# A change to a kernel

A Trainium2 kernel in Tile. Each change is traced through the code before it is run; then its result is given, and at the end why.

## The reference

~~~python
import numpy as np
import jax
import jax.numpy as jnp
def _softmax(x, axis=-1):
    return jax.nn.softmax(x, axis=axis)
def _gelu(x):
    return jax.nn.gelu(x, approximate=True)
def _silu(x):
    return jax.nn.silu(x)
def _sigmoid(x):
    return jax.nn.sigmoid(x)
def _layernorm(x, axis=-1, eps=1e-05):
    m = jnp.mean(x, axis=axis, keepdims=True)
    v = jnp.var(x, axis=axis, keepdims=True)
    return (x - m) / jnp.sqrt(v + eps)
def _scatter_add(tgt, idx, src, axis=0):
    return tgt.at[idx].add(src)
def _segment_sum(src, seg, n):
    return jax.ops.segment_sum(src, seg, n)
kernel_name = 'mk_cond_seq_d1_seqx_r2_8b4419'
def setup_inputs(seed: int=0):
    np.random.seed(seed)
    _w = jnp.asarray
    def _rec_inputs():
        import jax
        import jax.numpy as jnp
        _rk = jax.random.key(seed)
        x = -0.0003929 + 0.9999 * jax.random.normal(jax.random.fold_in(_rk, 1), (4, 1024, 512), jnp.float32)
        _lenS = 1024 - jax.random.randint(jax.random.fold_in(_rk, 7), (4,), 0, max(1, 1024 // 4) + 1, jnp.int32)
        _lenS2 = 1024 - jax.random.randint(jax.random.fold_in(_rk, 8), (4,), 0, max(1, 1024 // 4) + 1, jnp.int32)
        cond_256 = -0.0209273 + 1.04763 * jax.random.normal(jax.random.fold_in(_rk, 11), (4, 128), jnp.float32)
        return (x, cond_256)
    x, cond_256 = _rec_inputs()
    def _L0_cond_setup():
        import jax, jax.numpy as jnp
        import numpy as np
        EPS = 1e-06
        def act_quant(x):
            scale = 127.0 / jnp.clip(jnp.max(jnp.abs(x), axis=-1, keepdims=True), 1e-05, None)
            return jnp.clip(jnp.round(x * scale), -128.0, 127.0) / scale
        def weight_quant(w):
            scale = 1.0 / jnp.clip(jnp.mean(jnp.abs(w)), 1e-05, None)
            return jnp.clip(jnp.round(w * scale), -1.0, 1.0) / scale
        key = jax.random.key(seed)
        k0, k1, k2, k3, k4 = jax.random.split(key, 5)
        B, S, D, FF, C = (4, 2048, 512, 2048, 128)
        return {'x': jax.random.normal(k0, (B, S, D), jnp.float32), 'cond': jax.random.normal(k1, (B, C), jnp.float32), 'norm_w': jax.random.normal(k2, (D, C), jnp.float32) * 0.02, 'up_w': jax.random.normal(k3, (2 * FF, D), jnp.float32) * 0.02, 'down_w': jax.random.normal(k4, (D, FF), jnp.float32) * 0.02}
    _L0_cond_all = _L0_cond_setup()
    _L0_cond_in = {k: v for k, v in _L0_cond_all.items() if k in ('norm_w', 'up_w', 'down_w')}
    del _L0_cond_all
    return {'x': x, 'cond_256': cond_256, 'L0_cond_norm_w': _L0_cond_in['norm_w'], 'L0_cond_up_w': _L0_cond_in['up_w'], 'L0_cond_down_w': _L0_cond_in['down_w']}
def reference(x, cond_256, L0_cond_norm_w, L0_cond_up_w, L0_cond_down_w):
    import jax
    import jax.numpy as jnp
    def _L0_cond_ref(x, cond, norm_w, up_w, down_w):
        import jax, jax.numpy as jnp
        import numpy as np
        EPS = 1e-06
        def act_quant(x):
            scale = 127.0 / jnp.clip(jnp.max(jnp.abs(x), axis=-1, keepdims=True), 1e-05, None)
            return jnp.clip(jnp.round(x * scale), -128.0, 127.0) / scale
        def weight_quant(w):
            scale = 1.0 / jnp.clip(jnp.mean(jnp.abs(w)), 1e-05, None)
            return jnp.clip(jnp.round(w * scale), -1.0, 1.0) / scale
        scale = cond @ norm_w.T + 1.0
        ms = jnp.mean(x * x, axis=-1, keepdims=True)
        h = x * (scale[:, None, :] * jax.lax.rsqrt(ms + EPS))
        u = h @ up_w.T
        val, gate = jnp.split(u, 2, axis=-1)
        h = val * jax.nn.gelu(gate, approximate=False)
        hq = h + jax.lax.stop_gradient(act_quant(h) - h)
        wq = down_w + jax.lax.stop_gradient(weight_quant(down_w) - down_w)
        y = hq @ wq.T
        return y + x
    x = _L0_cond_ref(x, cond_256, L0_cond_norm_w, L0_cond_up_w, L0_cond_down_w)
    return x
_drawn_inputs = setup_inputs
def setup_inputs(seed=0):
    import zlib
    import numpy as np
    out = dict(_drawn_inputs(seed))
    spreads = {}
    factors = {}
    for name, (base, spread) in spreads.items():
        noise = np.random.default_rng([zlib.crc32(name.encode()), seed]).standard_normal(out[name].shape)
        drawn = base * np.exp(spread * noise) if base else spread * noise
        out[name] = jnp.asarray(drawn.astype(out[name].dtype))
    for name, factor in factors.items():
        out[name] = (out[name] * factor).astype(out[name].dtype)
    return out
~~~

## The kernel

This version passes the check below. Parts that the changes do not touch are left out, as marked.

~~~python
from contextlib import ExitStack
import concourse.bass as bass
import concourse.tile as tile
from concourse import bass_isa, mybir
from concourse.masks import make_identity
from concourse._compat import with_exitstack
F32 = mybir.dt.float32
F16 = mybir.dt.float16
BF16 = mybir.dt.bfloat16
F8 = mybir.dt.float8e4
I32 = mybir.dt.int32
AF = mybir.ActivationFunctionType
ALU = mybir.AluOpType
AX = mybir.AxisListType
PSUM = bass.MemoryType.PSUM
P = 128
EXPONENT = 0x7F800000
MAGIC = 1.5 * 2.0**23
EPS = 1e-6
W_UP = 2.0**12
X_UP = 2.0**8
C_ALL = 7
SX = {0: 0, 1: 1, 4: 2, 5: 3, 6: 4}
SY = {3: 0, 2: 1}
W_AT = {
# ... lines 26 to 38 left out
):
    nc = tc.nc
    PE, ACT, DVE, POOL, SP = nc.tensor, nc.scalar, nc.vector, nc.gpsimd, nc.sync
    B, S, D = x.shape
    C = cond.shape[1]
    FF = down_w.shape[1]
    TOK = 512
    HALF = D // 2
    NA = TOK // P
    NK = D // P
    NJ = FF // P
# ... lines 50 to 52 left out
    cpool = ctx.enter_context(tc.tile_pool(name="const", bufs=1))
    sm = ctx.enter_context(tc.tile_pool(name="small", bufs=2))
    wpool = ctx.enter_context(tc.tile_pool(name="work", bufs=2))
    psum = ctx.enter_context(tc.tile_pool(name="psum", bufs=2, space=PSUM))
    ident = cpool.tile([P, P], F32, name="ident")
    neghalf = cpool.tile([P, 4], F32, name="neghalf")
    DVE.memset(neghalf, -0.5)
    one = cpool.tile([P, 1], F32, name="one")
    DVE.memset(one, 1.0)
    ones = one.to_broadcast([P, P])
    R = cpool.tile([P, 2, NA * 2048], F32, name="R")
    M_AT = NA * C_ALL * HALF
    NSLOT = NJ + 2
    H = cpool.tile([P, NSLOT, 2, TOK], F32, name="H")
    wd = cpool.tile([P, 2, 4, NJ // 2, P], BF16, name="wd")
    wd8 = wd.bitcast(F8).rearrange("p c k j (o y) -> p c k j o y", y=2)
    SXY = cpool.tile([P, 2, 7, 2, HALF], F16, name="SXY")
# ... lines 70 to 82 left out
    rows_dram = tc.dram_tile([B, D], F32, name="rows_dram")
    def t_view(b):
        v = R[:, b % 2].bitcast(F16)[:, : NA * C_ALL * 2 * HALF]
        return v.rearrange("p (a c l k t) -> p a c l k t", a=NA, c=C_ALL, l=2, k=2)
    def q_view(b):
        v = R[:, b % 2].bitcast(BF16)
        return v.rearrange("p (a h j t) -> p a h j t", a=NA, h=2, j=NJ)
    def m_view(b, h):
        return R[:, b % 2, M_AT + TOK * h : M_AT + TOK * (h + 1)]
    XP = R[:, 0, 0:4096].bitcast(F16)
    XP = XP.rearrange("p (l k t) -> p l k t", l=2, k=NK)
# ... lines 94 to 96 left out
    A21 = R[:, 0, 6144 : 6144 + 768].bitcast(F16).rearrange("p (n w f) -> p n w f", n=3, w=2)
    def s_tile(g):
        if g >= NJ:
            return SXY[:, (g + 1) % 2]
        return S_more if g % 3 == 2 else SXY[:, g % 3]
    def h_slots(g, n=1):
        s = g % NSLOT
        return H[:, s : s + n]
    def pow2_floor(t):
        ti = t.bitcast(I32)
        DVE.tensor_scalar(ti, ti, EXPONENT, None, ALU.bitwise_and)
    def bank(tag, bufs, shape=None, name=None):
        return psum.tile(shape or [P, TOK], F32, name=name or tag, tag=tag, bufs=bufs)
    def po_bank(name, shape=None):
        return bank("po", 3, shape, name)
    scT = cpool.tile([P, NK, B], F32, name="scT")
    dx = cpool.tile([P, B], F32, name="dx")
    ux = cpool.tile([P, B], F32, name="ux")
# ... lines 115 to 119 left out
    def cond_load_rest():
        v = cond[1:].rearrange("b c -> (b c)").partition_broadcast(P)
        ACT.dma_start(out=cb[:, 1:].rearrange("p b c -> p (b c)"), in_=v)
    def cond_first_row():
        pc = bank("B", 1, name="pc")
        PE.matmul(pc[:, :C], ones[:1, :], cn, start=True, stop=True)
        return pc
    def cond_scale(b, rows):
        for k in range(NK):
            DVE.scalar_tensor_tensor(
                dots, nw[:, k], 1.0, rows[:, :C], ALU.mult, ALU.mult, accum_out=scT[:, k, b : b + 1]
            )
    def cond_scale_rest():
        n = B - 1
        v = H[:, 9:11].rearrange("p s h t -> p (s h t)")[:, : n * NK * C]
        v = v.rearrange("p (b k c) -> p b k c", b=n, k=NK)
        s = cb[:, 1:].rearrange("p b (o c) -> p b o c", o=1).to_broadcast([P, n, NK, C])
        w = nw.rearrange("p (o k) c -> p o k c", o=1).to_broadcast([P, n, NK, C])
        DVE.tensor_tensor(v, w, s, ALU.mult)
        DVE.tensor_reduce(scT[:, :, 1:].rearrange("p k b -> p b k"), v, AX.X, ALU.add)
    def cond_largest(b0, b1):
        v = scT[:, :, b0:b1]
        DVE.tensor_scalar(v, v, 1.0, None, ALU.add)
        mx = sm.tile([P, B], F32, name=f"mx_{b0}", tag="mx")[:, : b1 - b0]
        DVE.tensor_reduce(
            mx, v.rearrange("p k b -> p b k"), AX.X, ALU.max, apply_absolute_value=True
        )
        return mx
    def cond_over(mx, b0, b1, tag):
        pm = bank(tag, {"po": 3}.get(tag, 2), [B, P], f"pm_{b0}")[: b1 - b0]
        PE.transpose(pm, mx, ident)
        return pm
    def cond_range(pm, b0, b1):
        n = b1 - b0
        d4 = sm.tile([B, 1], F32, name=f"d4_{b0}", tag="d4")[:n]
        DVE.tensor_reduce(d4, pm, AX.X, ALU.max)
        DVE.tensor_scalar(d4, d4, 1e-30, None, ALU.max)
        pow2_floor(d4)
        dg = sm.tile([B, B], F32, name=f"dg_{b0}", tag="dg")[:n, :n]
        DVE.tensor_scalar(dg, ident[:n, :n], d4, 1.0 / X_UP, ALU.mult, ALU.mult)
        return dg
    def cond_spread(dg, b0, b1, tag):
        n = b1 - b0
        pd = bank(tag, {"po": 3}.get(tag, 2), [P, B], f"pd_{b0}")[:, :n]
        PE.matmul(pd, ones[:n, :], dg, start=True, stop=True)
        return pd
    def cond_undo(pd, b0, b1):
        DVE.reciprocal(ux[:, b0:b1], pd)
        if b0 == 0:
            DVE.tensor_scalar(scT[:, :, 0], scT[:, :, 0], ux[:, 0:1], None, ALU.mult)
        DVE.tensor_copy(dx[:, b0:b1], pd)
    def cond_rows():
        for b in range(1, B):
            SP.dma_start(out=rows_dram[b].rearrange("(k p) -> p k", p=P), in_=scT[:, :, b])
    def cond_load_scale(b):
        sc = wpool.tile([P, D], F32, name=f"sc_{b}", tag="sc", bufs=1)
        SP.dma_start(out=sc, in_=rows_dram[b].partition_broadcast(P))
        return sc
    def cond_bring(b, sc):
        DVE.tensor_scalar(sc, sc, ux[:, b : b + 1], None, ALU.mult)
    sw = cpool.tile([P, NJ, 2], F32, name="sw")
    sg0 = sm.tile([P, NJ, 2], F32, name="sg_0", tag="sg")
    up_v = up_w.rearrange("(t j p) d -> j p t d", t=2, p=P)
    W_SLOT = {1: 12, 2: 13, 0: 14}
    iv = {}
    pw = {}
    def wn(j):
        return H[:, W_SLOT[j % 3]]
    def wf(j):
        return H[:, 11 if j == 2 else 15 + j % 2].rearrange("p t (n f) -> p (t n) f", n=2)
    sf = H[:, 17].rearrange("p t (n f) -> p (t n) f", n=2)
    def w_load(j, ts=(1, 0)):
        for t in ts:
            SP.dma_start(out=wn(j)[:, t], in_=up_v[j][:, t])
    def w_largest(j, t0=0, t1=2):
        t = slice(t0, t1)
        am = sm.tile([P, 2], F32, name=f"wam_{j}_{t0}", tag="wam")[:, t]
        DVE.tensor_reduce(am, wn(j)[:, t], AX.X, ALU.max, apply_absolute_value=True)
        return am
    def w_factor(j, am, t0=0, t1=2):
        t = slice(t0, t1)
        pow2_floor(am)
        DVE.tensor_scalar(sw[:, j, t], am, 2.0**-100, 1.0 / W_UP, ALU.max, ALU.mult)
        if j not in iv:
            iv[j] = sm.tile([P, 2], F32, name=f"iv_{j}", tag="iv", bufs=3)
        DVE.reciprocal(iv[j][:, t], sw[:, j, t])
    def w_range(j, t0=0, t1=2):
        w_factor(j, w_largest(j, t0, t1), t0, t1)
    def w_gain(j):
        DVE.tensor_scalar(sg0[:, j, :], sw[:, j, :], dx[:, 0:1], None, ALU.mult)
    def w_scale(j, ts=(1, 0), eng=POOL):
        for t in ts:
            w, r = wn(j)[:, t], iv[j][:, t : t + 1]
            if eng is ACT:
                ACT.activation(w, w, AF.Copy, scale=r)
            else:
                eng.tensor_scalar(w, w, r, 1.0, ALU.mult, ALU.mult)
    def w_turn(j, banks=None, ts=(1, 0)):
        if j not in pw:
            pw[j] = banks or [po_bank(f"pw_{j}_{t}") for t in (1, 0)]
        for t in ts:
            n = 1 - t
            for k in range(NK):
                PE.transpose(
                    pw[j][n][:, k * P : (k + 1) * P], wn(j)[:, t, k * P : (k + 1) * P], ident
                )
    def a_parts(j):
        s = s_tile(j)
        return s[:, 0:2], A21[:, j % 3], s[:, 5]
    def w_high(j, ts=(1, 0)):
        gate, a21, a22 = a_parts(j)
        g, v = (p.rearrange("p (n f) -> p n f", n=2) for p in pw[j])
        if 1 in ts:
            ACT.copy(gate[:, :, 0], g)
        if 0 in ts:
            ACT.copy(a21[:, 0], v[:, 0])
            ACT.copy(a22[:, 0], v[:, 1])
    def w_low(j, ts=(1, 0)):
        gate, a21, a22 = a_parts(j)
        g, v = (p.rearrange("p (n f) -> p n f", n=2) for p in pw[j])
        if 1 in ts:
            DVE.tensor_tensor(gate[:, :, 1], g, gate[:, :, 0], ALU.subtract)
        if 0 in ts:
            DVE.tensor_tensor(a21[:, 1], v[:, 0], a21[:, 0], ALU.subtract)
            DVE.tensor_tensor(a22[:, 1], v[:, 1], a22[:, 0], ALU.subtract)
    def w_evac(j):
        for n in range(2):
            ACT.copy(wf(j)[:, 2 * n : 2 * n + 2].rearrange("p n f -> p (n f)"), pw[j][n])
    def s_sums(j):
        a11, a12, a21, a22 = (wf(j)[:, n] for n in range(4))
        POOL.tensor_tensor(sf[:, 0], a21, a22, ALU.add)
        POOL.tensor_tensor(sf[:, 2], a11, a21, ALU.subtract)
        POOL.tensor_tensor(sf[:, 1], sf[:, 0], a11, ALU.subtract)
        POOL.tensor_tensor(sf[:, 3], a12, sf[:, 1], ALU.subtract)
    def s_parts(j):
        s = s_tile(j)
        return (s[:, 2:5], sf[:, 0:3]), (s[:, 6:7], sf[:, 3:4])
    def s_high(j):
        for s, f in s_parts(j):
            ACT.copy(s[:, :, 0], f)
    def s_low(j, eng):
        for s, f in s_parts(j):
            eng.tensor_tensor(s[:, :, 1], f, s[:, :, 0], ALU.subtract)
    def s_spill(j):
        SP.dma_start(out=s_dram[j], in_=s_tile(j).rearrange("p c w f -> p (c w f)"))
    CUT = 5 * 2 * HALF
    def s_load_x(g):
        s = s_tile(g)[:, 0:5].rearrange("p c w f -> p (c w f)")
        SP.dma_start(out=s, in_=s_dram[g % NJ, :, :CUT])
    def s_load_y(g):
        s = s_tile(g)[:, 5:7].rearrange("p c w f -> p (c w f)")
        SP.dma_start(out=s, in_=s_dram[g % NJ, :, CUT:])
    wmean = cpool.tile([P, 1], F32, name="wmean")
    wsc = cpool.tile([P, 1], F32, name="wsc")
    wsum = cpool.tile([P, 2 * NK], F32, name="wsum")
    HF = FF // 2
    ND = 2 * NK
    def d_part(n):
        return R[:, 1, n * HF : (n + 1) * HF]
    def d_at(n):
        return n // 4 + 2 * (n % 2), n // 2 % 2, n % 2
    def d_load(n):
        c, u, _ = d_at(n)
        SP.dma_start(out=d_part(n), in_=down_w[c * P : (c + 1) * P, u * HF : (u + 1) * HF])
    def d_sum(n):
        jk = wpool.tile([P, HF], BF16, name=f"djk_{n}", tag="gm", bufs=1)
        ACT.activation(jk, d_part(n), AF.Abs, accum_out=wsum[:, n : n + 1])
    def d_total():
        part = sm.tile([P, 1], F32, name="wpart", bufs=1)
        DVE.tensor_reduce(part, wsum, AX.X, ALU.add)
        return part
    def d_mean(part):
        pm = po_bank("pmean", [P, 1])
        PE.matmul(pm, ones, part, start=True, stop=True)
        DVE.tensor_scalar(wmean, pm, 1.0 / (D * FF), 1e-5, ALU.mult, ALU.max)
        DVE.reciprocal(wsc, wmean)
    def d_round(n):
        dn = d_part(n)
        DVE.tensor_scalar(dn, dn, wsc, 1.0, ALU.mult, ALU.min)
        DVE.tensor_scalar(dn, dn, -1.0, MAGIC, ALU.max, ALU.add)
    tn = []
    def d_put(n):
        _, u, y = d_at(n)
        if y == 0:
            tn.append(wpool.tile([P, HF], BF16, name=f"tn_{n}", tag="v"))
        t8 = tn[-1].bitcast(F8).rearrange("p (f y) -> p f y", y=2)
        ACT.activation(t8[:, :, y], d_part(n), AF.Copy, bias=-MAGIC, saturate=False)
        if y:
            SP.dma_start_transpose(wd[:, n // 4, u], tn[-1])
    def w_block(name):
        k, y = W_AT[name]
        return wd8[:, :, k, :, :, y]
    D_SUMS = [("T1", "B12", "B11"), ("T2", "B22", "T1"), ("T3", "B22", "B12"), ("T4", "B21", "T2")]
    def d_sums(ns):
        for n, c in [(n, c) for n in ns for c in range(2)]:
            o, m, l = (w_block(name) for name in D_SUMS[n])
            DVE.tensor_tensor(o[:, c], m[:, c], l[:, c], ALU.subtract, saturate=False)
    def rsqrt(ssq, rs):
        DVE.tensor_scalar(ssq, ssq, 1.0 / D, EPS, ALU.mult, ALU.add)
        POOL.tensor_tensor(rs, ssq, neghalf[:, : rs.shape[-1]], ALU.pow)
    class Tokens:
        def __init__(self, b, a, at=None, nx_at=None):
            self.b, self.a = b, a
            if at is None:
                self.xn = wpool.tile([P, 2, D], F32, name=f"xn_{b}_{a}", tag="xn", bufs=1)
                self.xt = wpool.tile([P, 4, HALF], F32, name=f"xt_{b}_{a}", tag="xt", bufs=1)
            else:
                v = h_slots(at, 2)
                self.xn = v[:, 0]
                self.xt = v[:, 1].rearrange("p h (n d) -> p (h n) d", n=2)
            self.nx_at = nx_at
        def load(self):
            SP.dma_start(out=self.xn, in_=xv[self.b, self.a])
        def norm(self):
            b, a = self.b, self.a
            jk = self.xt.rearrange("p (h n) d -> p h (n d)", h=2)
            ssq = sm.tile([P, 2], F32, name=f"ssq_{b}_{a}", tag="ssq")
            self.rs = sm.tile([P, 2], F32, name=f"rs_{b}_{a}", tag="rs")
# ... lines 338 to 353 left out
        def sums(self):
            xn, xt = self.xn, self.xt
            b11, b21 = xn[:, 0, :HALF], xn[:, 0, HALF:]
            b12, b22 = xn[:, 1, :HALF], xn[:, 1, HALF:]
            POOL.tensor_tensor(xt[:, 3], b22, b12, ALU.subtract)
            POOL.tensor_tensor(xt[:, 1], b12, b11, ALU.subtract)
            POOL.tensor_tensor(xt[:, 2], xt[:, 3], b11, ALU.add)
            POOL.tensor_tensor(xt[:, 0], b21, xt[:, 2], ALU.subtract)
        def parts(self):
            nx = self.nx
            return [
                (nx[:, 0:2], self.xn[:, 0].rearrange("p (c d) -> p c d", c=2)),
                (nx[:, 2:3], self.xn[:, 1:2, HALF:]),
                (nx[:, 3:7], self.xt),
            ]
        def high(self):
            if self.nx_at is None:
                self.nx = wpool.tile(
                    [P, C_ALL, 2, HALF], F16, name=f"nx_{self.b}_{self.a}", tag="nx", bufs=1
                )
            else:
                v = h_slots(self.nx_at, 2).bitcast(F16).rearrange("p s h t -> p (s h t)")
                self.nx = v[:, : C_ALL * 2 * HALF].rearrange(
                    "p (c l d) -> p c l d", c=C_ALL, l=2
                )
            for n, f in self.parts():
                ACT.copy(n[:, :, 0], f)
        def low(self, eng):
            for n, f in self.parts():
                eng.tensor_tensor(n[:, :, 1], f, n[:, :, 0], ALU.subtract)
        def turn(self):
            SP.dma_start_transpose(
                t_view(self.b)[:, self.a].rearrange("p c l k t -> p (c l k) t"),
                self.nx.rearrange("p c l d -> p (c l d)"),
            )
    TERMS = [(w, 1 - w, k) for w in (1, 0) for k in range(2)] + [(0, 0, k) for k in range(2)]
    def product(c, g, ps, start, stop):
        s = s_tile(g)[:, SX[c] if c in SX else 5 + SY[c]]
        s = s.rearrange("p w (k f) -> p w k f", k=2)
        tv = t_view(g // NJ)
        o = ps.rearrange("p (a t) -> p a t", t=P)
        for n, (w, l, k) in enumerate(TERMS):
            PE.matmul(
                o, s[:, w, k, :], tv[:, :, c, l, k, :],
                start=start and n == 0, stop=stop and n == len(TERMS) - 1,
                skip_group_check=True,
            )
    def plain(j, t, h, ps):
        gate, a21, a22 = a_parts(j)
        a = [gate[:, 0], gate[:, 1]] if t else [a21, a22]
        a = [v.rearrange("p w (k f) -> p w k f", k=2) for v in a]
        terms = [(w, 1 - w, k) for k in range(NK) for w in (1, 0)]
        high = [(0, 0, k) for k in range(NK)]
        terms = high + terms if j < 2 else terms + high
        for n, (w, l, k) in enumerate(terms):
            PE.matmul(
                ps, a[k // 2][:, w, k % 2, :], XP[:, l, k, h * TOK : (h + 1) * TOK],
                start=n == 0, stop=n == len(terms) - 1,
            )
    sg = {0: sg0}
    def gains(b):
        sg[b] = sm.tile([P, NJ, 2], F32, name=f"sg_{b}", tag="sg")
        DVE.tensor_scalar(sg[b], sw, dx[:, b : b + 1], None, ALU.mult)
    def gain(g, t):
        return sg[g // NJ][:, g % NJ, t : t + 1]
    def h_half(g, h):
        return h_slots(g)[:, 0, h]
    def nothing():
        pass
    def plain_half(j, h, between=nothing):
        pg = bank(*(("A", 2) if h or j == 1 else ("B", 1)), name=f"pg_{j}_{h}")
        plain(j, 1, h, pg)
        t1 = wpool.tile([P, TOK], F32, name=f"g_{j}_{h}", tag="t1")
        ACT.activation(t1, pg, AF.Gelu, scale=gain(j, 1))
        between()
        pv = bank("E", 2, name=f"pv_{j}_{h}")
        plain(j, 0, h, pv)
        DVE.scalar_tensor_tensor(h_half(j, h), pv, gain(j, 0), t1, ALU.mult, ALU.mult)
    def plain_first(between):
# ... lines 433 to 438 left out
        for n, (t, w, l, k) in enumerate(order):
            if n in between:
                between[n]()
            a = [gate[:, 0], gate[:, 1]] if t else [a21, a22]
            a = a[k // 2].rearrange("p w (k f) -> p w k f", k=2)
            PE.matmul(
                ps[t], a[:, w, k % 2, :], XP[:, l, k, :TOK],
                start=w + l + k == 0, stop=l == 1 and k == NK - 1,
            )
        t1 = wpool.tile([P, TOK], F32, name="g_0_0", tag="t1")
# ... lines 449 to 451 left out
    def slot(
        g, x=nothing, y=nothing, z=nothing, early=nothing, mid=(nothing,) * 3, late=nothing
    ):
        up = g < B * NJ
        prev = live.pop(g - 1, None)
        def first_value():
            product(5, g, cur["A"], False, True)
            cur["t2"] = wpool.tile([P, TOK], F32, name=f"t2_{g}", tag="t2")
            ACT.copy(cur["t2"], cur["A"])
        early()
        if up:
            cur = live[g] = {}
            cur["A"] = bank("A", 2, name=f"A_{g}")
            product(0, g, cur["A"], True, True)
            pb = bank("B", 1, name=f"B_{g}")
            ACT.copy(pb, cur["A"])
            cur["E"] = bank("E", 2, name=f"E_{g}")
            product(4, g, cur["E"], True, True)
            cur["v"] = wpool.tile([P, TOK], F32, name=f"v_{g}", tag="v")
            ACT.copy(cur["v"], cur["E"])
            if not prev:
                first_value()
            product(1, g, pb, False, True)
            cur["t1"] = wpool.tile([P, TOK], F32, name=f"t1_{g}", tag="t1")
            ACT.activation(cur["t1"], pb, AF.Gelu, scale=gain(g, 1))
        if prev:
            product(3, g - 1, prev["A"], False, True)
            DVE.scalar_tensor_tensor(
                h_half(g - 1, 0), prev["A"], gain(g - 1, 0), prev["t1"], ALU.mult, ALU.mult
            )
        x()
        if up and prev:
            first_value()
        mid[0]()
        y()
        if prev:
            product(2, g - 1, prev["E"], False, True)
            DVE.tensor_tensor(prev["t2"], prev["E"], prev["t2"], ALU.add)
        mid[1]()
        if prev:
            ACT.activation(prev["t2"], prev["t2"], AF.Gelu, scale=gain(g - 1, 1))
        if up:
            product(6, g, cur["A"], False, True)
            DVE.tensor_tensor(cur["v"], cur["A"], cur["v"], ALU.add)
        mid[2]()
        if prev:
            DVE.scalar_tensor_tensor(
# ... lines 499 to 502 left out
    def pair_max(b, i, h):
        v = h_slots(b * NJ + 2 * i, 2)[:, :, h].rearrange("p j t -> p t j")
        m = m_view(b, h)
        if i == 0:
            return [lambda: DVE.tensor_reduce(m, v, AX.X, ALU.max, apply_absolute_value=True)]
        gm = []
        def largest():
            gm.append(wpool.tile([P, TOK], F32, name=f"gm_{b}_{i}_{h}", tag="gm", bufs=1))
            DVE.tensor_reduce(gm[0], v, AX.X, ALU.max, apply_absolute_value=True)
        return [largest, lambda: DVE.tensor_tensor(m, m, gm[0], ALU.max)]
    ready = sm.tile([P, 1], F32, name="ready", bufs=1)
    DVE.memset(ready, 0.0)
    def get_ready():
        POOL.partition_all_reduce(ready, ready, P, bass_isa.ReduceOp.max)
    def am_tile(b):
        return wpool.tile([P, 2 * TOK], F32, name=f"am_{b}", tag="am", bufs=1)
    def token_max(b, h, am):
        c = slice(h * TOK, (h + 1) * TOK)
        POOL.partition_all_reduce(am[:, c], m_view(b, h), P, bass_isa.ReduceOp.max)
    def token_scale(h, am):
        c = slice(h * TOK, (h + 1) * TOK)
        yield 0.5, lambda: DVE.tensor_scalar(
            am[:, c], am[:, c], 1e-5, 1.0 / 127.0, ALU.max, ALU.mult
        )
        def part(n):
            c = slice(n * P, (n + 1) * P)
            return lambda: DVE.reciprocal(am[:, c], am[:, c])
        for n in range(h * NA, (h + 1) * NA):
            yield 0.9, part(n)
    def token_turn(b, am, h0=0, h1=2):
        c = slice(h0 * TOK, h1 * TOK)
        SP.dma_start(out=am_dram[b : b + 1, c], in_=am[0:1, c])
    def token_undo(b, dq, h0=0, h1=2):
        n = slice(h0 * NA, h1 * NA)
        v = am_dram[b : b + 1, h0 * TOK : h1 * TOK].rearrange("o (n p) -> p (o n)", p=P)
        SP.dma_start(out=dq[:, n], in_=v)
        def bring():
            DVE.reciprocal(dq[:, n], dq[:, n])
            DVE.tensor_scalar(dq[:, n], dq[:, n], wmean, None, ALU.mult)
        return bring
    def grid_of(b, i, h):
        return h_slots(b * NJ + 2 * i, 2)[:, :, h], q_view(b)[:, :, h, 2 * i : 2 * i + 2]
    def by_tile(v):
        return v.rearrange("p j (a t) -> p a j t", a=NA)
    def quant_scale(b, i, h, s):
        v, _ = grid_of(b, i, h)
        r = s[:, h * TOK : (h + 1) * TOK].rearrange("p (o t) -> p o t", o=1)
        DVE.tensor_tensor(v, v, r.to_broadcast([P, 2, TOK]), ALU.mult)
    def quant_round(b, i, h):
        v, q = grid_of(b, i, h)
        DVE.tensor_scalar(q, by_tile(v), MAGIC, MAGIC, ALU.add, ALU.subtract)
    def quant_up(b, i, h):
        v, _ = grid_of(b, i, h)
        ACT.activation(v, v, AF.Copy, bias=MAGIC)
    def quant_down(b, i, h):
        v, q = grid_of(b, i, h)
        ACT.activation(q, by_tile(v), AF.Copy, bias=-MAGIC)
    def rows_of(b, h, a):
        r = b * S + h * TOK + a * P
        return slice(r, r + P)
    def down_load(b, h, a):
        xr = wpool.tile([P, D], F32, name=f"xr_{b}_{h}_{a}", tag="xr")
        SP.dma_start(out=xr, in_=xf[rows_of(b, h, a), :])
        return xr
    def down_mm(b, h, a, po, js, y0=0, y1=2):
        q = q_view(b)
        n = NJ // 2
        for j in js:
            PE.matmul(
                po.rearrange("p (y c o) -> p y c o", c=2, o=P),
                q[:, a, h, j],
                wd8[:, :, j // n, j % n, :, y0:y1].rearrange("p c o y -> p y c o"),
                start=j == 0, stop=j == NJ - 1,
            )
    def down_end(b, h, a, po, xr, dq, c=slice(None), eng=SP):
        n = h * NA + a
        DVE.scalar_tensor_tensor(xr, po, dq[:, n : n + 1], xr, ALU.mult, ALU.add)
        eng.dma_start(out=of[rows_of(b, h, a), c], in_=xr)
    class Pair:
        def __init__(self, b, a):
            self.b, self.a = b, a
            self.s = {}
        def part(self, h, u, dt=BF16):
            v = R[:, self.b % 2].bitcast(dt)
            v = v.rearrange("p (a h u n) -> p a h u n", a=NA, h=2, u=2)
            return v[:, self.a, h, u]
        def sum1(self, place):
            self.s[1] = place.bitcast(BF16)
            DVE.tensor_tensor(self.s[1], self.part(1, 0), self.part(1, 1), ALU.add)
        def sums(self, place2=None, place4=None):
            a11, a12, a21 = self.part(0, 0), self.part(0, 1), self.part(1, 0)
            self.s[2] = place2.bitcast(F16) if place2 is not None else self.part(0, 0, F16)
            self.s[4] = place4.bitcast(F16) if place4 is not None else self.part(0, 1, F16)
            DVE.tensor_tensor(a21, a11, a21, ALU.subtract)
            DVE.tensor_tensor(self.s[2], self.s[1], a11, ALU.subtract)
            DVE.tensor_tensor(self.s[4], a12, self.s[2], ALU.subtract)
            self.s[3] = a21
        def product(self, w, name, bank, half, start, stop, both=False):
# ... lines 601 to 603 left out
            for j in range(n):
                m, po = t[:, :, j], bank[:, half * HALF : (half + 1) * HALF]
                po = po.rearrange("p (c o) -> p c o", c=2)
                if both and j == 0:
                    m = m.rearrange("p (y c) o -> p y c o", y=1).to_broadcast([P, 2, 2, P])
                    po = bank.rearrange("p (y c o) -> p y c o", y=2, c=2)
                PE.matmul(
                    po, w[:, j], m, start=start and j == 0, stop=stop and j == n - 1,
                    skip_group_check=True,
                )
        def first(self, banks):
            self.banks = k1, _, k3 = banks
            self.product(self.part(0, 0), "B11", k1, 1, True, True, True)
            ACT.copy(k1[:, :HALF], k1[:, HALF:])
            self.product(self.s[1], "T1", k3, 0, True, True)
            self.product(self.part(0, 1), "B21", k1, 0, False, True)
        def third(self, xrs, dq):
            k1, k2, k3 = self.banks
            self.xrs, self.dq = xrs, dq
            self.product(self.s[2], "T2", k1, 1, False, True)
            ACT.copy(k2[:, HALF:], k1[:, HALF:])
            for h in range(2):
                self.onto(h, k3[:, :HALF], slice(HALF, D))
        def fourth(self):
            k1, k2, _ = self.banks
            self.product(self.s[4], "B22", k1, 1, False, True)
            self.product(self.s[3], "T3", k2, 1, False, True)
            ACT.copy(k2[:, :HALF], k2[:, HALF:])
            self.onto(0, k1, slice(None))
        def fifth(self):
            k2 = self.banks[1]
            self.product(self.part(1, 1), "T4", k2, 0, False, True)
            self.onto(1, k2, slice(None))
            for h in range(2):
                SP.dma_start(out=of[rows_of(self.b, h, self.a), :], in_=self.xrs[h])
        def onto(self, h, v, c):
            n = h * NA + self.a
            xr = self.xrs[h][:, c]
            DVE.scalar_tensor_tensor(xr, v, self.dq[:, n : n + 1], xr, ALU.mult, ALU.add)
    ctx.enter_context(tc.manual_schedule())
    start_t = sm.tile([P, 1], F32, name="start_t", bufs=1)
    eps = sm.tile([P, 1], F32, name="eps", bufs=1)
# ... lines 646 to 650 left out
    def first_load(n, m=1):
        SP.dma_start(
            out=X0[:, n : n + m],
            in_=xf[n * P : (n + m) * P, :].rearrange("(s p) d -> p s d", p=P),
        )
    ssq0 = sm.tile([P, 8], F32, name="ssq0", bufs=1)
    rs0 = sm.tile([P, 8], F32, name="rs0", bufs=1)
    def first_sum(n, eng=ACT):
        v, j, a = X0[:, n], junk[:, n % 4], ssq0[:, n : n + 1]
        if eng is ACT:
            ACT.activation(j, v, AF.Square, accum_out=a)
        else:
            eng.scalar_tensor_tensor(j, v, 1.0, v, ALU.mult, ALU.mult, accum_out=a)
    def rsqrt_start(t, y):
        z = sm.tile([P, NA], F32, name="newton", bufs=1)
        ACT.activation(z, t, AF.Sqrt, scale=1.0 / D, bias=eps)
        DVE.tensor_scalar(t, t, 1.0 / D, EPS, ALU.mult, ALU.add)
        DVE.reciprocal(y, z)
        DVE.tensor_tensor(z, y, y, ALU.mult)
        DVE.scalar_tensor_tensor(z, z, -0.5, t, ALU.mult, ALU.mult)
        DVE.scalar_tensor_tensor(y, z, 1.5, y, ALU.add, ALU.mult)
    def first_scale(n, eng):
        r = rs0[:, n : n + 1]
        if eng is ACT:
            ACT.activation(X0[:, n], X0[:, n], AF.Copy, scale=r)
        else:
            eng.tensor_scalar(X0[:, n], X0[:, n], r, 1.0, ALU.mult, ALU.mult)
    def first_turn(n, pts):
        for k in range(NK):
            c = (n % NA) * P
            PE.transpose(pts[k][:, c : c + P], X0[:, n, k * P : (k + 1) * P], ident)
    def first_high(h, k, pt):
        c = slice(h * TOK, (h + 1) * TOK)
        ACT.activation(XP[:, 0, k, c], pt, AF.Copy, scale=scT[:, k, 0:1])
    def first_low(h, k, pt, eng=DVE):
        c = slice(h * TOK, (h + 1) * TOK)
        eng.scalar_tensor_tensor(
            XP[:, 1, k, c], pt, scT[:, k, 0:1], XP[:, 0, k, c], ALU.mult, ALU.subtract
        )
    def keep_warm(n):
        pz = bank("A", 2, name="pz")
        for i in range(n):
            PE.matmul(pz, warm[:, :P], warm, start=True, stop=True)
    first_load(0, 2)
    first_load(2, 2)
# ... lines 696 to 717 left out
    cond_undo(pd, 0, 1)
    ptx = [po_bank(f"ptx_0_{k}") for k in range(3)] + [bank("A", 2, name="ptx_0_3")]
    for n in (3, 0, 2, 1):
        first_turn(n, ptx)
# ... lines 722 to 736 left out
    def second_part():
        w_turn(0, ts=(0,))
        w_high(0, (0,))
        w_low(0, (0,))
        w_scale(1, (1,), ACT)
        for k in range(1, NK):
            first_low(0, k, ptx[k])
        ACT.activation(start_t, neghalf[:, 0:1], AF.Gelu)
    D_LOAD = {0: (4, 5), 1: (6, 7), 2: (0, 1), 3: (2, 3)}
    D_SUM = {1: (4, 5), 2: (6, 7), 3: (0, 1), 4: (2, 3)}
    D_ROUND = {5 + n: n for n in range(ND)}
    TOKENS = {6: 0, 8: 1, 10: 2, 12: 3}
    PAIRS = {
# ... lines 750 to 753 left out
    def first_batch(j, sc):
# ... lines 755 to 763 left out
        t = toks.get(j)
        odd = t is not None and j not in TOKENS
        if j + 1 < NJ:
            s_sums(j + 1)
# ... lines 768 to 796 left out
        for i, h in pairs[2:]:
            for f in pair_max(0, i, h):
                f()
        if t and not odd:
            t.norm()
        if t and not odd:
            t.scale(sc)
        for n in D_SUM.get(j, ()):
# ... lines 805 to 815 left out
    def second_slot():
        w_turn(1)
        w_high(1)
        w_low(1, (1,))
        w_range(2)
        w_gain(2)
        w_scale(2)
        w_low(1, (0,))
    def third_slot():
        w_turn(2)
        w_high(2)
        w_low(2)
        w_evac(2)
        first_scale(4, ACT)
        first_scale(5, DVE)
        first_scale(6, ACT)
        first_scale(7, DVE)
    def other_half():
        ptx = [po_bank(f"ptx_1_{k}") for k in range(3)] + [bank("A", 2, name="ptx_1_3")]
        for n in range(NA, 2 * NA):
            first_turn(n, ptx)
        for k in range(NK):
            first_high(1, k, ptx[k])
            first_low(1, k, ptx[k])
    def s_all(j):
        s_high(j)
        s_low(j, POOL)
        s_spill(j)
# ... lines 844 to 897 left out
    for j in range(3, NJ):
        if j == 5:
            sc = cond_load_scale(1)
        if j == 6:
            cond_bring(1, sc)
        first_batch(j, sc if j >= 5 else None)
    PIECES = [
        (0, 0), (0, 1), (1, 0), (1, 1), (2, 0), (2, 1), (3, 1), (4, 1), (5, 1), (6, 1), (7, 1),
        (3, 0), (4, 0), (5, 0), (6, 0), (7, 0),
    ]
    BY_VECTOR = {(0, 0), (0, 1), (1, 0), (4, 0), (6, 0), (7, 0), (7, 1)}
    DOWN = {10: 0, 11: 1, 12: 2, 13: 3}
    SLOT_US = 9.07
    PAIR_US = 6.2 - 5.1
    D_SUM_AT = {(1, 9): ((0,), (2,)), (1, 10): ((1,), (3,))}
    D_SUM_US = 2.3
    OWN_US = 3.0
    class Filler:
        def __init__(self):
            self.items = []
        def add(self, slot, cost, f, due=None):
            self.items.append((slot, cost, f, due))
        def run(self, now, budget):
            n = 0
            while n < len(self.items):
                slot, cost, f, due = self.items[n]
                assert due is None or now <= due, (now, due)
                if slot > now or (cost > budget and due != now):
                    n += 1
                    if slot <= now:
                        break
                    continue
                del self.items[n]
                budget -= cost
                f(now)
            return budget
    AFTER = {"x": "y", "y": "z"}
    def after(now, n=1):
        j, p = now
        for _ in range(n):
            j, p = (j, AFTER[p]) if p in AFTER else (j + 1, "x")
        return j, p
    def add_pair(dve, act, b, i, h, at, then=None):
        steps = pair_max(b, i, h)
        for n, f in enumerate(steps):
            def go(now, f=f, last=n == len(steps) - 1):
                f()
                if last and then:
                    then(now)
            dve.add(at, 1.25 if n == 0 else 0.72, go)
    def add_pieces(dve, act, b, s, pieces, at):
        for i, h in pieces:
            slot = min(2 * i + 2, min(DOWN) - (2 if h else 1))
            def go(now, i=i, h=h, slot=slot):
                quant_scale(b, i, h, s)
                if (i, h) in BY_VECTOR:
                    quant_round(b, i, h)
                else:
                    act.add(after(now), 1.05, lambda now: quant_up(b, i, h), (slot, "y"))
                    act.add(after(now), 1.05, lambda now: quant_down(b, i, h), (slot, "y"))
            cost = 1.29 + (0.8 if (i, h) in BY_VECTOR else 0)
            dve.add(at, cost, go, (slot, "z" if (i, h) in BY_VECTOR else "x"))
    def old_places(a):
        if a == 0:
            v = wpool.tile([P, 2, D], F32, name="sq_0", tag="xn", bufs=1)
            u = wpool.tile([P, 4, HALF], F32, name="sr_0", tag="xt", bufs=1)
            return v[:, 0], v[:, 1], u.rearrange("p n d -> p (n d)")[:, :D]
        if a == 1:
            v = wpool.tile([P, C_ALL, 2, HALF], F16, name="sq_1", tag="nx", bufs=1)
            v = v.rearrange("p c l d -> p (c l d)").bitcast(F32)
            return [v[:, n * D : (n + 1) * D] for n in range(3)]
        v = h_slots(B * NJ, 2).rearrange("p s h t -> p (s h) t")
        return [v[:, n] for n in range(3)]
    state = {}
    for b in range(1, B):
        dve, act = Filler(), Filler()
        gains(b)
        am = am_tile(b - 1)
        dq = state[b - 1] = sm.tile([P, 2 * NA], F32, name=f"dq_{b}", tag="dq")
        last_pair = NJ // 2 - 1
        for h in range(2):
            add_pair(
                dve, act, b - 1, last_pair, h, (0, "xz"[h]),
                lambda now, h=h: token_max(b - 1, h, am),
            )
        for h in range(2):
            for cost, f in token_scale(h, am):
                dve.add((1, "x"), cost, lambda now, f=f: f())
        add_pieces(dve, act, b - 1, am, PIECES, (2, "x"))
        for i in range(NJ // 2 - 1):
            for h in range(2):
                add_pair(dve, act, b, i, h, (2 * i + 3, "x"))
        steps = {}
        pairs = {}
        if b + 1 < B:
            sc = cond_load_scale(b + 1)
            bring = lambda b=b, sc=sc: cond_bring(b + 1, sc)
            steps[1, "z"] = [(bring, (0.4, 0))]
            p0 = b * NJ + 12
            plan = [
                (None, p0, ((6, "z"), (7, "x"), (7, "y"), (9, "y"), (10, "x"), (10, "z"))),
                (p0 + 4, None, ((9, "y"), (10, "x"), (10, "y"), (11, "y"), (12, "x"), (12, "x"))),
                (None, None, ((10, "y"), (11, "x"), (11, "y"), (13, "x"), (13, "y"), (13, "z"))),
                (p0 + 2, p0 + 4, ((9, "z"), (12, "x"), (12, "y"), (14, "x"), (14, "y"), (14, "z"))),
            ]
            for a, (at, nx_at, places) in enumerate(plan):
                def make(a=a, at=at, nx_at=nx_at, b=b):
                    toks[a] = Tokens(b + 1, a, at, nx_at)
                    toks[a].load()
                fs = [
                    make,
                    lambda a=a: toks[a].norm(),
                    lambda a=a, sc=sc: toks[a].scale(sc),
                    lambda a=a: toks[a].high(),
                    lambda a=a: toks[a].low(DVE),
                    lambda a=a: toks[a].turn(),
                ]
                costs = ((0, 0), (0, 1.6), (0, 1.5), (0, 2.1), (2.6, 0), (0, 0))
                for place, f, c in zip(places, fs, costs):
                    steps.setdefault(place, []).append((f, c))
        for j in range(NJ):
            g = b * NJ + j
            down = b + 1 < B and j in DOWN
            if down:
                pair, a = pairs[j], DOWN[j]
                xrs = [down_load(b - 1, h, a) for h in range(2)]
            early_sums, late_sums = D_SUM_AT.get((b, j), ((), ()))
            left = SLOT_US + PAIR_US * down - OWN_US + 0.4
            left -= D_SUM_US * (len(early_sums) + len(late_sums))
            mine = {p: [sum(c[e] for _, c in steps.get((j, p), ())) for e in range(2)] for p in "xyz"}
            left -= sum(mine[p][0] for p in "xyz")
            act_left = {"x": 2.7, "y": 2.2 if down else 1.1, "z": 0}
            def run(p):
                nonlocal left
                for f, _ in steps.get((j, p), ()):
                    f()
                if p == "x":
                    cap = min(left, 3.9 - mine["x"][0] - (0 if down else mine["y"][0]))
                    left -= cap - dve.run((j, p), cap)
                elif p == "z":
                    left = dve.run((j, p), left)
                if p != "z":
                    act.run((j, p), act_left[p] - mine[p][1])
            def early():
                if down:
                    pair.first([po_bank(f"po_{b}_{a}_{n}") for n in range(3)])
                    pair.sums()
                    next_pair()
                d_sums(early_sums)
            def next_pair():
                if b + 1 < B and j + 1 in DOWN:
                    pairs[j + 1] = Pair(b - 1, DOWN[j + 1])
                    pairs[j + 1].sum1(h_slots(g + 1)[:, 0, 0])
            def more_sums():
                d_sums(late_sums)
                next_pair()
            mid = [nothing] * 3
            if j + 1 == min(DOWN):
                mid[0] = more_sums
            if down:
                mid = [lambda: (pair.third(xrs, dq), d_sums(late_sums)), pair.fourth, lambda: (loads(), pair.fifth())]
            def loads():
                if NJ + 2 <= g + 2 < B * NJ:
                    s_load_x(g + 2)
                if NJ + 2 <= g + 1 < B * NJ:
                    s_load_y(g + 1)
            def late():
                if b == 1 and j + 1 == min(DOWN):
                    for n in range(3):
                        PE.matmul(
                            po_bank(f"po_set_{n}").rearrange("p (a t) -> p a t", t=P),
                            s_tile(g + 1)[:, 0, 0, :P], t_view(b)[:, :, 0, 0, 0, :],
                            start=True, stop=True,
                        )
            if b + 1 == B and j in DOWN and DOWN[j] < 3:
                pairs[DOWN[j]] = Pair(b - 1, DOWN[j])
                places = old_places(DOWN[j])
                pairs[DOWN[j]].sum1(places[0])
                pairs[DOWN[j]].sums(*places[1:])
            if j == 4:
                token_turn(b - 1, am)
            if j == 5:
                bring_dq = token_undo(b - 1, dq)
            if j == 6:
                bring_dq()
            if j == NJ - 1:
                get_ready()
            elif b == 1 and j == 0:
                get_ready()
            slot(g, lambda: run("x"), lambda: run("y"), lambda: run("z"), early, mid, late)
            if not down:
                loads()
        assert not act.items and not dve.items, (b, dve.items, act.items)
    b = B - 1
    am = am_tile(b)
    dq = sm.tile([P, 2 * NA], F32, name="dq_end", tag="dq")
    last = NJ // 2 - 1
    XO = SXY.rearrange("p s c w f -> p (s c w f)").bitcast(F32)
    OLD_AT = {(0, 1): 1792, (1, 1): 2304, (0, 2): 2816, (1, 2): 0, (0, 3): 512}
    old_x = {}
    def old_load(h, a):
        if (h, a) in OLD_AT:
            at = OLD_AT[h, a]
            xr = XO[:, at : at + D]
            SP.dma_start(out=xr, in_=xf[rows_of(b - 1, h, a), :])
        else:
            xr = down_load(b - 1, h, a)
        old_x[h, a] = xr
    old = [pairs[a] for a in range(3)]
    def old_banks(a):
        if a % 2 == 0:
            return [po_bank(f"po_{b}_{a}_{n}") for n in range(3)]
        return [bank(t, 1 if t == "B" else 2, name=f"po_{b}_{a}_{t}") for t in "BAE"]
    def old_first(a):
        old[a].first(old_banks(a))
    def old_third(a):
        old[a].third([old_x[h, a] for h in range(2)], state[b - 1])
    for at in ((0, 0), (1, 0), (0, 1), (1, 1), (0, 2)):
        old_load(*at)
    old_first(0)
    def half_max(h):
        for f in pair_max(b, last, h):
            f()
        token_max(b, h, am)
    def first_half():
        half_max(0)
        scale = [f for _, f in token_scale(0, am)]
        old_third(0)
        old_first(1)
        old[0].fourth()
        for f in scale[:3]:
            f()
        old_third(1)
        old[0].fifth()
        for f in scale[3:]:
            f()
        token_turn(b, am, 0, 1)
    mid = (nothing, lambda: old_first(2), nothing)
    slot(B * NJ, x=first_half, z=lambda: half_max(1), mid=mid)
    def half_steps(h):
        for i in range(NJ // 2):
            yield lambda i=i: quant_scale(b, i, h, am)
            if i % 3 == 2:
                yield lambda i=i: quant_round(b, i, h)
            else:
                def rounds(i=i):
                    quant_up(b, i, h)
                    quant_down(b, i, h)
                yield rounds
    XR = R[:, (b - 1) % 2, 0 : 2 * NA * D].rearrange("p (n d) -> p n d", d=D)
    def last_loads():
        for n in range(2 * NA):
            SP.dma_start(out=XR[:, n], in_=xf[rows_of(b, n // NA, n % NA), :])
    work = list(half_steps(0))
    for at in ((1, 2), (0, 3)):
        old_load(*at)
    old_load(1, 3)
    old[1].fourth()
    old_third(2)
    for f in work[:1]:
        f()
    old[1].fifth()
    for f in work[1:2]:
        f()
    last_loads()
    pos = [bank("AE"[h], 2, name=f"po_{b}_3_{h}") for h in range(2)]
    down_mm(b - 1, 0, 3, pos[0], range(NJ // 2))
    old[2].fourth()
    for f in work[2:7]:
        f()
    down_mm(b - 1, 0, 3, pos[0], range(NJ // 2, NJ))
    down_mm(b - 1, 1, 3, pos[1], range(NJ))
    old[2].fifth()
    for f in work[7:11]:
        f()
    for h in range(2):
        down_end(b - 1, h, 3, pos[h], old_x[h, 3], state[b - 1])
    for f in work[11:]:
        f()
    work = [f for _, f in token_scale(1, am)] + [lambda: token_turn(b, am, 1, 2)]
    work += list(half_steps(1))
    for h in range(2):
        bring_dq = token_undo(b, dq, h, h + 1)
        if h == 0:
            pos = [po_bank(f"po_end_0_{a}") for a in range(3)] + [bank("E", 2, name="po_end_0_3")]
        else:
            pos = [bank(t, 1 if t == "B" else 2, name=f"po_end_1_{n}") for n, t in enumerate("ABEA")]
        ys = [2] * (NA - 1) + [1 if h else 2]
        cut = NJ - 4
        for j in range(0, cut, 2):
            for a in range(NA):
                down_mm(b, h, a, pos[a][:, : HALF * ys[a]], (j, j + 1), 0, ys[a])
            for f in work[:4]:
                f()
            del work[:4]
        for f in work:
            f()
        work = []
        bring_dq()
        for a in range(NA):
            c, xr = slice(0, HALF * ys[a]), XR[:, h * NA + a]
            down_mm(b, h, a, pos[a][:, c], range(cut, NJ), 0, ys[a])
            down_end(b, h, a, pos[a][:, c], xr[:, c], dq, c)
    c = slice(HALF, D)
    po = po_bank("po_end")[:, c]
    down_mm(b, h, a, po, range(NJ), 1, 2)
    down_end(b, h, a, po, xr[:, c], dq, c, ACT)
_INS = ["x", "cond_256", "L0_cond_norm_w", "L0_cond_up_w", "L0_cond_down_w"]
_OUTS = [((4, 1024, 512), "float32")]
def kernel(**inputs):
    import numpy as _np
    import concourse.bacc as _bacc
    import concourse.tile as _tile
    from concourse import mybir as _mybir
    from concourse.bass_utils import run_bass_kernel_spmd as _run
    nc = _bacc.Bacc("TRN2", target_bir_lowering=False, num_devices=1)
    arrays, args = {}, []
    for name in _INS:
        a = _np.ascontiguousarray(inputs[name])
        arrays[f"in_{name}_dram"] = a
        args.append(nc.dram_tensor(f"in_{name}_dram", a.shape, _mybir.dt.from_np(a.dtype), kind="ExternalInput").ap())
    for i, (shape, dtype) in enumerate(_OUTS):
        dt = _mybir.dt.from_np(_np.dtype(dtype))
        args.append(nc.dram_tensor(f"out_{i}_dram", shape, dt, kind="ExternalOutput").ap())
    with _tile.TileContext(nc) as tc:
        glu_quant_kernel(tc, *args)
    r = _run(nc, [arrays], core_ids=[0])
    got = tuple(r.results[0][f"out_{i}_dram"] for i in range(len(_OUTS)))
    return got[0]
~~~

## The check

Each version is built for the chip and then run in the instruction-level simulator with its race detector on. The run must end, and the outputs must be finite and agree with the reference within bounds. A version can fail by a data race, a semaphore race, a deadlock, NaN or inf, wrong values, a read of memory that it has not written, or a refusal by the build. The simulator fills memory that was never written with NaN and refuses most reads of bytes that still belong to an earlier tile. Tile gives a tile its slot at its first write; tiles of one tag take their slots in the order in which the code first writes them, while other ready work may be reordered; a deadlock over slots is found when the kernel is built.

## Change 1, to the kernel above

~~~diff
--- before.py
+++ after.py
@@ -1023,7 +1023,8 @@
                 xrs = [down_load(b - 1, h, a) for h in range(2)]
             early_sums, late_sums = D_SUM_AT.get((b, j), ((), ()))
             left = SLOT_US + PAIR_US * down - OWN_US + 0.4
-            left -= D_SUM_US * (len(early_sums) + len(late_sums))
+            more = D_SUM_US * len(late_sums) + 0.7 * (j + 1 == min(DOWN) and b + 1 < B)
+            left -= D_SUM_US * len(early_sums) + more
             mine = {p: [sum(c[e] for _, c in steps.get((j, p), ())) for e in range(2)] for p in "xyz"}
             left -= sum(mine[p][0] for p in "xyz")
             act_left = {"x": 2.7, "y": 2.2 if down else 1.1, "z": 0}
@@ -1032,7 +1033,7 @@
                 for f, _ in steps.get((j, p), ()):
                     f()
                 if p == "x":
-                    cap = min(left, 3.9 - mine["x"][0] - (0 if down else mine["y"][0]))
+                    cap = min(left, 3.9 - mine["x"][0] - (0 if down else mine["y"][0] + more))
                     left -= cap - dve.run((j, p), cap)
                 elif p == "z":
                     left = dve.run((j, p), left)
@@ -1042,7 +1043,6 @@
                 if down:
                     pair.first([po_bank(f"po_{b}_{a}_{n}") for n in range(3)])
                     pair.sums()
-                    next_pair()
                 d_sums(early_sums)
             def next_pair():
                 if b + 1 < B and j + 1 in DOWN:
@@ -1055,7 +1055,7 @@
             if j + 1 == min(DOWN):
                 mid[0] = more_sums
             if down:
-                mid = [lambda: (pair.third(xrs, dq), d_sums(late_sums)), pair.fourth, lambda: (loads(), pair.fifth())]
+                mid = [lambda: (pair.third(xrs, dq), d_sums(late_sums)), lambda: (pair.fourth(), next_pair()), lambda: (loads(), pair.fifth())]
             def loads():
                 if NJ + 2 <= g + 2 < B * NJ:
                     s_load_x(g + 2)
@@ -1063,12 +1063,12 @@
                     s_load_y(g + 1)
             def late():
                 if b == 1 and j + 1 == min(DOWN):
-                    for n in range(3):
-                        PE.matmul(
-                            po_bank(f"po_set_{n}").rearrange("p (a t) -> p a t", t=P),
-                            s_tile(g + 1)[:, 0, 0, :P], t_view(b)[:, :, 0, 0, 0, :],
-                            start=True, stop=True,
-                        )
+                    banks = [po_bank(f"po_set_{n}") for n in range(3)]
+                    PE.matmul(
+                        banks[1].rearrange("p (a t) -> p a t", t=P),
+                        s_tile(g + 1)[:, 0, 0, :P], t_view(b)[:, :, 0, 0, 0, :],
+                        start=True, stop=True,
+                    )
             if b + 1 == B and j in DOWN and DOWN[j] < 3:
                 pairs[DOWN[j]] = Pair(b - 1, DOWN[j])
                 places = old_places(DOWN[j])
@@ -1167,8 +1167,10 @@
         f()
     down_mm(b - 1, 0, 3, pos[0], range(NJ // 2, NJ))
     down_mm(b - 1, 1, 3, pos[1], range(NJ))
+    for f in work[7:10]:
+        f()
     old[2].fifth()
-    for f in work[7:11]:
+    for f in work[10:11]:
         f()
     for h in range(2):
         down_end(b - 1, h, 3, pos[h], old_x[h, 3], state[b - 1])
@@ -1176,8 +1178,8 @@
         f()
     work = [f for _, f in token_scale(1, am)] + [lambda: token_turn(b, am, 1, 2)]
     work += list(half_steps(1))
+    bring_dq = [token_undo(b, dq, h, h + 1) for h in range(2)]
     for h in range(2):
-        bring_dq = token_undo(b, dq, h, h + 1)
         if h == 0:
             pos = [po_bank(f"po_end_0_{a}") for a in range(3)] + [bank("E", 2, name="po_end_0_3")]
         else:
@@ -1193,7 +1195,7 @@
         for f in work:
             f()
         work = []
-        bring_dq()
+        bring_dq[h]()
         for a in range(NA):
             c, xr = slice(0, HALF * ys[a]), XR[:, h * NA + a]
             down_mm(b, h, a, pos[a][:, c], range(cut, NJ), 0, ys[a])
~~~

### Trace

1. The hunks in the diff's order.
 - Budget: `more` is formed from `D_SUM_US`, `late_sums` and 0.7, and taken off `left`.
 - `cap` also loses `more` where `down` is false.
 - `early` loses `next_pair()`.
 - `mid[1]` for `down` becomes `pair.fourth()` then `next_pair()`: H slot (g+1) % 18 and R's q area.
 - `late`: three `po_set_{n}` tiles are created, and only `banks[1]` gets a matmul. This touches PSUM tag "po", bufs 3.
 - Tail: `work[7:10]` moves ahead of `old[2].fifth()`, leaving `work[10:11]` after it. This touches H, `q_view(3)` and `am`.
 - Tail: `bring_dq` becomes a list of two `token_undo` calls made before the loop over h, touching `am_dram` and `dq`.
 - Tail: `bring_dq()` becomes `bring_dq[h]()`.

2. The budget lines. With b=1, j=9: `D_SUM_AT` gives late sums `(2,)`, so `more` = 2.3 + 0.7 = 3.0. `left` starts at 9.07 − 3.0 + 0.4 = 6.47 and falls by 2.3 for the early sum and by 3.0, to 1.17, before `mine` is taken off. At b=2, j=9, `more` is 0.7. Can a smaller budget strand items? `Filler.run` runs an item at its due place whatever the budget (`due != now`), while items with no due place can slide. The closing assertion `not act.items and not dve.items` catches a remainder at build time. At b=1, j=9 about 3 less is offered at "x" and about 0.7 less over the whole slot; at b=2, j=9 the whole-slot loss is again 0.7. Later trips offer 6.47 + 1.1 less their own steps where `down`, and j=14 and 15 offer 6.47 less theirs. The last pair for i=6 may start at (15, "x"). A total loss of 0.7 five or six slots before the end is small; the exact queue was not followed item by item, so a slight doubt stays.

3. `next_pair` moved. Take b=1, j=10, g=26. Before, `sum1` for `Pair(0, 1)` wrote `h_slots(27)[:, 0, 0]` (slot 27 % 18 = 9) in `early`; now it is written after `pair.fourth`. Who reads it? `pair.first` (T1 product) and `sums`, both in `early` of j=11, which comes later in the code. When is slot 9 overwritten? `h_half(27, 0)` is written in `slot(28)`, after those reads. Its sources `part(1, 0)` and `part(1, 1)` are pieces with h=1, whose due slot is min(2i+2, 8), so they are finished before j=10. The current pair's `sums` rewrites `part(1, 0)` of its own `a` only. At j=11 the place is `h_slots(28)`, which is token 0's `nx_at` = p0 = 28; that token's `turn` is at (10, "z"), earlier in the code, and Tile orders the overwrite behind that DMA's read. At j=12 it is `h_slots(29)`, the second slot of the same view. At j=13, `j + 1 in DOWN` fails. At j=9, `more_sums` still supplies the first pair. The move is clean.

4. `po_set`. Which bank needs its written-bits set? In `first`, k1 is opened with `both` and start over all 512 columns, and k3 is started on half 0. k2 is written by `ACT.copy`, then accumulated by products with `start=False`. By the Trainium skill's PSUM page, such matmuls add only where the bit is set, and ScalarE writes do not set it. So only k2's bank matters.
 Does the one remaining matmul hit it? Slots go by first write: `po_set_1` takes a slot s; then k1 takes s+1, k3 s+2, and k2, first written in `third`, takes s again. The next pair repeats k1, k3, k2, so k2 stays on s, while the start on k3's half 0 clears bits only in k3's own slot, not in s. The set matmul covers `(a t)` = 512 columns and 128 partitions. `old[0]` and `old[2]` continue the same order of first writes, and no other "po" tile comes between. If slots went by call order, k2 as second tile would match `banks[1]` as well. The two unwritten tiles receive no slot. The suspicion of a dropped seed does not hold.

5. `work[7:10]`. `half_steps(0)` yields scale and rounding per i, so indices 7, 8 and 9 are the rounding of i=3 and the scale and rounding of i=4. They write `q_view(3)` in `R[:, 1]`, h=0. The highest f32 column is for a=3, h=0: 6144 to 7168, below `M_AT` = 4·7·256 = 7168, so `m_view(3, 1)` survives. `old[2].fifth` reads `part(1, 1)` of batch 2 in `R[:, 0]` and PSUM. Nothing in these three steps waits on `fifth`, and `fifth` waits on nothing they produce; the order on VectorE merely changes.

6. `bring_dq`. The new line is `bring_dq = [token_undo(b, dq, h, h + 1) for h in range(2)]`. Does `token_undo` only build a closure? No: its body runs `SP.dma_start(out=dq[:, n], in_=v)` at call time, with `v = am_dram[b : b + 1, h0 * TOK : h1 * TOK]`, and only `bring` is deferred. For h=0 it reads columns 0 to 511 of row 3; `token_turn(b, am, 0, 1)` in `first_half` has written those. For h=1 it reads columns 512 to 1023 of row 3.
 Who writes them? `token_turn(b, am, 1, 2)`, and that is a lambda in `work`: `work = [f for _, f in token_scale(1, am)] + [lambda: token_turn(b, am, 1, 2)]`. It is called by `for f in work[:4]` inside the loop at h=0. `token_scale(1, am)` yields 1 + 4 = 5 steps, so the lambda is index 5, in the second group of four, at j=2 of the first half. That is after the list comprehension.

7. Does some earlier write fill those bytes? `token_turn(b - 1, am)` at j == 4 for b = 1, 2, 3 writes rows 0, 1 and 2 in full. Row 3 is written by the two tail calls only. So the second half of row 3 has no earlier writer under any name.
 Could Tile's ordering save it? Dependencies follow the code: the DMA into `dq[:, 4:8]` comes first, the later `token_turn` becomes a write after that read, and both sit on SP under `manual_schedule`. The read therefore precedes the write on every schedule. Before the change, `token_undo` for h=1 was called at the head of trip h=1, after `work` had drained.

8. What follows: `dq[:, 4:8]` receives never-written DRAM, which the simulator fills with NaN. `bring_dq[1]()` takes its reciprocal and multiplies by `wmean`, and `down_end` for h=1 would carry it into the rows of batch 3's second half. The allocation of `am_dram` is in left-out lines, but its writers and readers are all printed.

9. Weighing. The budget change leaves a small doubt, and the pair move, the set matmul and the moved work close. The early `token_undo` for h=1 is certain: it reads 512 floats of `am_dram` row 3 that nothing has written. The read is met first and NaN in the output is its consequence, so the forecast is a read of unwritten memory, with NaN as the other way the same fault could be reported.

Verdict before the run: it reads memory that it has not written, or goes out of bounds (chance of passing: 3 in 100).

### Result

The version produced NaN or inf.

~~~text
NonfiniteError: am_dram_92 has 512 nan elements, 100%
~~~

## Trying a fix

Steps 6 and 7 found this: the 512 NaN elements of `am_dram_92` are columns 512 to 1023 of row 3, read by `token_undo` for h=1 before the queued `token_turn` lambda. The repair must issue that read after its write.

~~~diff
--- before.py
+++ after.py
@@ -1177,7 +1177,10 @@
     for f in work[11:]:
         f()
-    work = [f for _, f in token_scale(1, am)] + [lambda: token_turn(b, am, 1, 2)]
+    bring_dq = [token_undo(b, dq, 0, 1)]
+    def turn_last():
+        token_turn(b, am, 1, 2)
+        bring_dq.append(token_undo(b, dq, 1, 2))
+    work = [f for _, f in token_scale(1, am)] + [turn_last]
     work += list(half_steps(1))
-    bring_dq = [token_undo(b, dq, h, h + 1) for h in range(2)]
     for h in range(2):
         if h == 0:
~~~

`turn_last` writes row 3's second half and then reads it, so Tile makes the load wait for the store. It stays one item of `work`, which holds 22 items against 24 places at h=0, so `bring_dq[1]` exists before trip h=1, and the load still precedes the h=0 output stores. Columns 4 to 7 of `dq` are disjoint from those used at h=0. A second fault hidden in the tail is the small remaining risk. Chance of passing: 94 in 100.

The patched version passed the check.

The pass confirms that issuing the h=1 load directly after its `token_turn` removes the fault; the patched version was not run on a chip. The patch cures the fault and gives up only the load's place before the loop: it still precedes the h=0 output stores. No other printed `token_undo` precedes its `token_turn`. The budget, pair, `po_set` and `work` hunks passed together, and no run tested one alone.

## Why change 1 failed

The deciding rule is Tile's, not the chip's: dependencies follow the order of the calls. In straight code outside `tile_critical`, a write called after a read of the same bytes, where Tile sees both, waits for that read and can never feed it.

In the kernel before the change, `token_undo` for h=1 stood at the head of trip h=1, after `work` had drained, and that place alone protected it.

A chip would be harmed: it would load whatever DRAM held, and `bring` and `down_end` would scale half of the last batch's rows with it (not run).

The trace in hindsight. The forecast was right about the cause: steps 6 and 7 decided it.

Four claims are false. Step 2: "about 3 less is offered at "x"". At b=1, j=9 the cap goes from min(1.87, 3.9) = 1.87 to min(1.17, 0.9) = 0.9, which is 0.97 less. Also in step 2, "runs an item at its due place whatever the budget" is too wide: `run` breaks at the first ready item that does not fit and is not due, so an item due behind it is not reached. Step 2's "Later trips offer 6.47 + 1.1 less their own steps where `down`" fails at b=1, j=10, where `D_SUM_AT` takes off another 4.6 and leaves 2.97 before those steps. Step 9: "the forecast is a read of unwritten memory" named the wrong report; the run reported NaN, which the step ranked second, on `am_dram` itself and not on an output.

The patched version, which keeps the budget, pair, `po_set` and `work` changes, settles the doubt of step 2 as far as the build and the simulator go. Step 2's queue was not followed item by item, so that part rested on a guess.

To carry over. When a change hoists a call that returns a closure, check which instructions the call issues at once, and that every writer of the bytes they read, including writers deferred in a list of lambdas, is called earlier in the code.
